# A change to a kernel

A Trainium2 kernel in raw Bass. Each change is traced through the code before it is run; then its result is given, and at the end why.

## The inputs

From the reference program:

~~~python
kernel_name = 'mk_decoder_preln_d4_seqx_r8_040d6f'
~~~

The reference program's inputs, by name, type and shape:

~~~text
x: float32 [8, 128, 128]
ctx_1024: float32 [8, 128, 128]
mask_BxS2_bf1: bool [8, 128]
L0_attn_ln_w: float32 [128]
L0_attn_ln_b: float32 [128]
L0_attn_W_in: float32 [128, 512]
L0_attn_conv_w: float32 [256, 1, 4]
L0_attn_conv_b: float32 [256]
L0_attn_W_xproj: float32 [256, 136]
L0_attn_W_dt: float32 [8, 256]
L0_attn_b_dt: float32 [256]
L0_attn_A_log: float32 [256, 64]
L0_attn_D: float32 [256]
L0_attn_W_out: float32 [256, 128]
L0_xattn_W_q: float32 [128, 128]
L0_xattn_W_kv: float32 [128, 256]
L0_xattn_W_c: float32 [128, 128]
L0_ffn_gate_weight: float32 [8, 128]
L0_ffn_w_gate: float32 [8, 64, 128]
L0_ffn_w_up: float32 [8, 64, 128]
L0_ffn_w_down: float32 [8, 128, 64]
L0_ffn_ws_gate: float32 [128, 128]
L0_ffn_ws_up: float32 [128, 128]
L0_ffn_ws_down: float32 [128, 128]
L1_attn_qkv_w: float32 [384, 128]
L1_attn_qkv_b: float32 [384]
L1_attn_proj_w: float32 [128, 128]
L1_attn_proj_b: float32 [128]
L1_attn_rel_pos_emb: float32 [255, 128]
L1_xattn_W: float32 [128, 256]
L1_xattn_b: float32 [128]
L1_ffn_Wg: float32 [128, 16]
L1_ffn_bg: float32 [16]
L1_ffn_bias: float32 [16]
L1_ffn_W1: float32 [16, 128, 256]
L1_ffn_b1: float32 [16, 256]
L1_ffn_W2: float32 [16, 256, 128]
L1_ffn_b2: float32 [16, 128]
L2_attn_wq: float32 [128, 128]
L2_attn_wk: float32 [128, 32]
L2_attn_wv: float32 [128, 32]
L2_attn_wo: float32 [128, 128]
L2_xattn_w_sim: float32 [384]
L2_xattn_b_sim: float32 [1]
L2_xattn_W_qv: float32 [512, 128]
L2_xattn_b_qv: float32 [128]
L2_ffn_ln1_w: float32 [128]
L2_ffn_ln1_b: float32 [128]
L2_ffn_ln2_w: float32 [128]
L2_ffn_ln2_b: float32 [128]
L2_ffn_Wqkv: float32 [128, 384]
L2_ffn_bqkv: float32 [384]
L2_ffn_Wo: float32 [128, 128]
L2_ffn_bo: float32 [128]
L2_ffn_gate_W: float32 [128, 8]
L2_ffn_fc1_w: float32 [8, 512, 128]
L2_ffn_fc1_b: float32 [8, 512]
L2_ffn_fc2_w: float32 [8, 128, 512]
L2_ffn_fc2_b: float32 [8, 128]
L3_attn_W_attn: float32 [128, 256]
L3_attn_b_attn: float32 [256]
L3_attn_W_k2: float32 [128, 128]
L3_attn_b_k2: float32 [128]
L3_attn_W_proj: float32 [128, 128]
L3_attn_b_proj: float32 [128]
L3_xattn_Wq: float32 [128, 128]
L3_xattn_bq: float32 [128]
L3_xattn_Wk: float32 [128, 128]
L3_xattn_bk: float32 [128]
L3_xattn_Wv: float32 [128, 128]
L3_xattn_bv: float32 [128]
L3_xattn_Wo: float32 [128, 128]
L3_xattn_bo: float32 [128]
L3_ffn_shared_up: float32 [512, 128]
L3_ffn_shared_gate: float32 [512, 128]
L3_ffn_shared_down: float32 [128, 512]
L3_ffn_routed_up: float32 [7, 512, 128]
L3_ffn_routed_gate: float32 [7, 512, 128]
L3_ffn_routed_down: float32 [7, 128, 512]
L3_ffn_router_w: float32 [7, 128]
~~~

## The kernel

This version passes the check below. Parts that the changes do not touch are left out, as marked.

~~~python
from contextlib import ExitStack
import numpy as np
import concourse.bass as bass
from concourse import mybir
F32 = mybir.dt.float32
BF16 = mybir.dt.bfloat16
U8 = mybir.dt.uint8
U32 = mybir.dt.uint32
I32 = mybir.dt.int32
ACT = mybir.ActivationFunctionType
ALU = mybir.AluOpType
AX = mybir.AxisListType
B, S, D = 8, 128, 128
T = B * S
HALF = 512
H, DH = 16, 8
HG = 4
NG = H // HG
EPS = 1e-5
NEG = -1.0e30
BIG = float(2 ** 30)
INNER, STATE, RANK, TAPS = 256, 64, 8, 4
# ... lines 23 to 29 stand in the diff
    def inc(self, instruction):
        instruction.then_inc(self.sem, 1)
# ... lines 32 to 36 left out
    def done(self, engine, instruction):
        engine.wait_ge(self.sem, self.inc(instruction))
# ... lines 39 to 44 left out
class Tally:
    def __init__(self, sem):
        self.sem, self.n, self.base = sem, 0, 0
    def by(self, n):
        self.n += n
        return n
    def at(self, n):
        return self.base + n
class Ring:
    def __init__(self, sem, depth, spare=0):
        self.sem, self.depth, self.spare = sem, depth, spare
# ... lines 56 to 61 left out
    table, at = {}, 0
    for name, n in name_shapes:
        table[name] = (at, n)
        at += n
    return table, at
# ... lines 67 to 73 stand in the diff
         ("L1a_q", D), ("L1a_k", D), ("L1a_v", D), ("L1a_o", D), ("L1a_bq", 1), ("L1a_bk", 1),
         ("L1x_w1", D), ("L1x_w2", D),
# ... lines 76 to 89 left out
SMALL_AT, SMALL_N = layout(SMALL)
ROWS_AT, ROWS_N = layout(ROWS)
class Model:
    def __init__(self, nc, ctx, dram):
        self.nc, self.dram = nc, dram
        self.n_norm = self.n_attn = self.n_tail = self.n_moe = self.n_route = 0
        def sb(name, shape, dt=F32):
            return ctx.enter_context(nc.sbuf_tensor(name, shape, dt))
        def sem(name):
            return ctx.enter_context(nc.semaphore(name))
        self.X = sb("X", [S, B, D])
# ... lines 101 to 105 left out
        self.mamba_pack = sb("mamba_pack", [128, MAMBA_N])
        self.small_pack = sb("small_pack", [128, SMALL_N])
# ... lines 108 to 110 left out
        self.causalb, self.strictb = sb("causalb", [S, S], BF16), sb("strictb", [S, S], BF16)
        self.flipb = sb("flipb", [S, S], BF16)
# ... lines 113 to 120 stand in the diff
        self.masked_cos, self.masked_sin = sb("masked_cos", [D, B, S]), sb("masked_sin", [D, B, S])
        self.q_mask, self.k_mask = sb("q_mask", [128, T], BF16), sb("k_mask", [128, T], BF16)
# ... lines 123 to 126 left out
        self.stored = sem("stored")
# ... lines 128 to 138 left out
        self.w_loaded = [sem(f"w_loaded{e}") for e in range(2)]
        self.up_done = Ring(sem("up_done"), 2)
# ... lines 141 to 149 left out
        self.sb, self.sem = sb, sem
# ... lines 151 to 158 left out
    def w(self, name, rows=slice(0, 128)):
        for table, pack in ((MAMBA_AT, self.mamba_pack), (SMALL_AT, self.small_pack)):
            if name in table:
                at, n = table[name]
                return pack[rows, at:at + n]
        raise KeyError(name)
    def row(self, name):
        at, n = ROWS_AT[name]
        return self.row_pack[:, at:at + n]
def bcast_mid(ap, n):
    return ap.unsqueeze(1).to_broadcast([ap.shape[0], n, ap.shape[1]])
def bcast_last(ap, n):
    return ap.unsqueeze(2).to_broadcast([ap.shape[0], ap.shape[1], n])
def start_stage(nc, m):
    d = m.dram
    with nc.Block() as block:
        @block.sync
        def _(sp):
            sp.dma_start(m.X[:], d["x"]).then_inc(m.loaded_x, 16)
            sp.dma_start(m.mamba_pack[:], d["mamba"]).then_inc(m.loaded_mamba, 16)
# ... lines 179 to 209 left out
class Norm:
    def __init__(self, nc, m, ctx, src, dst, weight=None, bias=None):
# ... lines 212 to 218 left out
        self.ps = ctx.enter_context(nc.psum_tensor(f"norm_ps{n}", [D, T], F32))
    def emit(self, block, complete=None):
        nc, m, n, src, dst, ps = self.nc, self.m, self.n, self.src, self.dst, self.ps
        stats, mv, ve, rstd, weight, bias = self.stats, self.mv, self.ve, self.rstd, self.weight, self.bias
        HB = B // 2
# ... lines 224 to 272 left out
def project(nc, m, jobs):
    with ExitStack() as ctx:
        ps = [ctx.enter_context(nc.psum_tensor(f"proj_ps{m.n_proj}_{i}", [128, HALF], F32)) for i in range(4)]
# ... lines 276 to 282 left out
        def _(pe):
            for u, (j, half) in enumerate(units):
                weights, sources = jobs[j][1:3]
# ... lines 286 to 292 left out
        def _(act):
            for u, (j, half) in enumerate(units):
                out, weights, sources, bias, func = (*jobs[j], None)[:5]
# ... lines 296 to 305 left out
def attention_inputs(nc, m, parts, v_source=None, v_weight=None, v_bias=None, turn=None, fresh=False):
    call = m.n_proj
    slots = 2 if turn else 4
    units = [(j, half) for j in range(len(parts)) for half in range(2)]
    with ExitStack() as ctx:
        ps = [[ctx.enter_context(nc.psum_tensor(f"in_ps{call}_{i}_{k}", [128, HALF], F32))
# ... lines 312 to 385 left out
def attend(nc, m, QT, KT, O, bias, beside=None):
# ... lines 387 to 389 left out
    UNITS = B * NG
    with ExitStack() as ctx:
        sb = lambda name, shape, dt=F32: ctx.enter_context(nc.sbuf_tensor(f"{name}_a{call}", shape, dt))
        ps = lambda name, shape: ctx.enter_context(nc.psum_tensor(f"{name}{call}", shape, F32))
# ... lines 394 to 400 left out
        PO, back = ps("PO", [128, NG, S]), ps("back", [S, NG, 128])
# ... lines 402 to 413 left out
        def _(pe):
# ... lines 415 to 419 left out
            def score(u):
                g, b = u % NG, u // NG
                rows = slice(32 * g, 32 * g + 32)
# ... lines 423 to 433 left out
            def weigh(u):
                g, b = u % NG, u // NG
                pe.wait_ge(m.pt_copied, U0 + u + 1)
                if g == 0 and b >= 1:
                    pe.wait_ge(m.po_copied, B0 + b)
                for j in range(HG):
                    t = nc.tensor.matmul(PO[32 * j:32 * j + 32, g, :], m.V[:, b, g * HG + j, :], PTs[u % 4][:, j, :],
                                         start=True, stop=True)
                t.then_inc(m.weighed, 1)
# ... lines 443 to 504 left out
        def _(act):
# ... lines 506 to 513 left out
            def evacuate(b):
# ... lines 515 to 517 left out
                nc.scalar.activation(POs[b % 2][:], PO[:], ACT.Copy).then_inc(m.po_copied, 1)
# ... lines 519 to 525 left out
def out_project(nc, m, O, weight, bias_row=None, bias_times=1.0, target=None, norm=None):
    Y = m.X if target is None else target
    n = m.n_tail
    m.n_tail += 1
    with ExitStack() as ctx:
        OT = ctx.enter_context(nc.sbuf_tensor(f"OT{n}", [D, T], F32))
        ps = ctx.enter_context(nc.psum_tensor(f"tail_t{n}", [D, T], F32))
        py = ctx.enter_context(nc.psum_tensor(f"tail_y{n}", [S, B, D], F32))
# ... lines 534 to 538 left out
        halves = [slice(0, HALF), slice(HALF, T)]
# ... lines 540 to 552 left out
        def _(act):
            for half in range(2):
                act.wait_ge(m.proj, base_p + half + 1)
                nc.scalar.activation(OT[:, halves[half]], ps[:, halves[half]], ACT.Copy).then_inc(m.evac, 1)
# ... lines 557 to 567 left out
class EarlyWork:
# ... lines 569 to 572 left out
        self.mask = m.O[:].rearrange("p b d -> p (b d)")
    def emit(self, block):
# ... lines 575 to 592 stand in the diff
            nc.vector.tensor_reduce(table[:], m.rel[:].rearrange("p c (h d) -> p c h d", h=H), AX.X,
                                    ALU.add).then_inc(summed, 1)
# ... lines 595 to 602 left out
        def _(act):
            act.wait_ge(m.loaded_rest, 80)
            nc.scalar.activation(mask, m.mask8[:], ACT.Copy).then_inc(widened, 1)
            act.wait_ge(widened, 1)
            nc.scalar.activation(m.q_mask[0:1, :], mask[0:1, :], ACT.Copy)
            nc.scalar.activation(m.k_mask[0:1, :], mask[0:1, :], ACT.Copy, scale=-BIG)
            act.wait_ge(turned, 1)
# ... lines 610 to 616 stand in the diff
            pool.wait_ge(widened, 1)
            pool.wait_ge(m.loaded_small, 16)
            view = mask.rearrange("p (b s) -> p b s", b=B)
            for out, name in ((m.masked_cos, "rope0c"), (m.masked_sin, "rope0s")):
                nc.gpsimd.tensor_tensor(out[:], view, bcast_mid(m.w(name), B), ALU.mult)
            for out, name in ((m.causalb, "causal"), (m.strictb, "strict"), (m.flipb, "flip")):
                nc.gpsimd.tensor_copy(out[:], m.w(name))
            nc.gpsimd.tensor_scalar(m.not_earlierb[:], m.w("causal"), 0.0, -1.0, ALU.is_gt, ALU.add)
def add_products(nc, m, terms, bias_row=None):
    with ExitStack() as ctx:
        py = ctx.enter_context(nc.psum_tensor(f"sum_y{m.n_proj}", [S, B, D], F32))
# ... lines 628 to 652 left out
        sb = lambda name, shape, dt=F32: outer.enter_context(nc.sbuf_tensor(name, shape, dt))
# ... lines 654 to 663 left out
def mamba_inputs(nc, m, u, gate, delta, du, A, A_pairs, D_order, B2, C2, Cz, du_stored):
    with ExitStack() as ctx:
        sb = lambda name, shape, dt=F32: ctx.enter_context(nc.sbuf_tensor(name, shape, dt))
        ps = lambda name, rows=128: ctx.enter_context(nc.psum_tensor(name, [rows, HALF], F32))
# ... lines 668 to 685 left out
        HB = B // 2
        halves = range(2)
        block = ctx.enter_context(nc.Block())
        @block.sync
        def _(sp):
            for h in halves:
                sp.wait_ge(du_ready, h + 1)
                for c in range(IC):
                    rows = m.dram["du_rows"][h * HB:(h + 1) * HB, c, :, :].rearrange("b r t -> r b t")
# ... lines 695 to 815 left out
def mamba_output(nc, m, gate, y):
    W_out = m.w("W_out").rearrange("p (c n) -> p c n", c=IC)
    with ExitStack() as ctx:
        py = ctx.enter_context(nc.psum_tensor("mamba_y", [S, B, D], F32))
        norm = Norm(nc, m, ctx, m.X, m.XN)
        early = EarlyWork(nc, m, ctx, norm.ps)
        gated = m.sem("mamba_gated")
# ... lines 823 to 848 left out
def scan_block(nc, m, u, delta, du, A_pairs, D_order, B2, C2, Cz, du_stored):
    UNITS, PER, DEEP = B * IC, 8, 3
    TILES = UNITS * PER
    with ExitStack() as ctx:
        sb = lambda name, shape, dt=F32: ctx.enter_context(nc.sbuf_tensor(name, shape, dt))
# ... lines 854 to 862 left out
        Y = ctx.enter_context(nc.psum_tensor("Y", [128, 4, 2, PAIRS], F32))
        YT = ctx.enter_context(nc.psum_tensor("YT", [128, 4, S], F32))
        spread_loaded = [m.sem(f"spread_loaded{k}") for k in range(R)]
        multiplied, decayed, fed, scanned, c_placed, summed, sum_copied, sum_turned, y_copied, zeroed = (
# ... lines 867 to 871 left out
        def _(sp):
            rows = m.dram["du_rows"]
# ... lines 874 to 894 left out
        def _(pe):
# ... lines 896 to 925 left out
            def turn_back(n):
# ... lines 927 to 930 left out
                for j in range(2):
                    rows = slice(64 * j, 64 * j + 64)
# ... lines 933 to 947 left out
        def _(act):
            def place_c(b):
                if b:
                    act.wait_ge(summed, IC * b)
                for j in range(2):
                    rows = slice(64 * j, 64 * j + 64)
# ... lines 954 to 961 left out
            def copy_y(n):
                b, c = n // IC, n % IC
                if n == 0:
                    for stored in du_stored:
                        act.wait_ge(stored, 16 * IC)
                act.wait_ge(sum_turned, n + 1)
                nc.scalar.activation(du[:, c, b * S:(b + 1) * S], YT[:, n % 2, :], ACT.Copy).then_inc(y_copied, 1)
# ... lines 969 to 994 left out
class Route:
    def __init__(self, nc, m, ctx, E, weight, kind, comb, rows=(), onehot=None, ps=None):
        self.nc, self.m, self.E, self.weight, self.kind, self.comb, self.rows = nc, m, E, weight, kind, comb, rows
# ... lines 998 to 1001 left out
        sb = lambda name, shape, dt=F32: ctx.enter_context(nc.sbuf_tensor(f"{name}_r{n}", shape, dt))
        self.val, self.eq = sb("val", [S, B, EP]), sb("eq", [S, B, EP])
        self.best, self.index = sb("best", [S, B, 8]), sb("index", [S, B, 8], U32)
        self.indexf, self.wt, self.tmp = sb("indexf", [S, B, 2]), sb("wt", [S, B, 2]), sb("tmp", [S, B])
        self.ps = ps if ps is not None else ctx.enter_context(nc.psum_tensor(f"logits{n}", [S, B, EP], F32))
    def emit(self, block):
        nc, m, n, E, EP, kind, comb = self.nc, self.m, self.n, self.E, self.EP, self.kind, self.comb
        val, eq, best, index, indexf = self.val, self.eq, self.best, self.index, self.indexf
        wt, tmp, ps = self.wt, self.tmp, self.ps
# ... lines 1011 to 1062 left out
                steps.done(dve, nc.vector.tensor_tensor(out, bcast_mid(m.w("iota16")[:, 0:EP], B),
                                                        bcast_last(indexf[:, :, k], EP), ALU.is_equal))
# ... lines 1065 to 1088 left out
def sparse_stage(nc, m, layer, routed, FC, kind, func, weights, source, rows=(), b2=None, gated=False, last=False,
                 residual=None, affine=None):
    E, EP = routed, 16 if routed > 8 else 8
    NB = E + (2 * T - E) // 128
    GROUPS = [range(q, min(q + 4, NB)) for q in range(0, NB, 4)]
    call = m.n_moe
    m.n_moe += 1
# ... lines 1096 to 1106 stand in the diff
        sem = lambda name: m.tally(name)
        onehot = sb("onehot", [S, EP, 16], BF16)
        seen, place, count = sb("seen", [S, N]), sb("place", [S, EP, 16]), sb("count", [S, EP, 16])
# ... lines 1110 to 1120 stand in the diff
        if gated:
            U = [bank(f"U{i}") for i in range(2)]
            silu = [sb(f"silu{i}", [128, HALF]) for i in range(2)]
            shared = sb("shared", [128, WIDTH])
            shared_hid = [m.pos_bias[:].rearrange("p (c x) s -> p c (x s)", c=FC), sb("shared_hid", [128, FC, HALF])[:]]
# ... lines 1126 to 1130 left out
        begun = sem("begun")
        norm = None if last else Norm(nc, m, ctx, m.X, m.XN)
# ... lines 1133 to 1144 stand in the diff
        rank = turned_ps[0]
        four = lambda t: t[:].rearrange("p (j d) -> p j d", j=4)
        halves = [slice(0, B // 2), slice(B // 2, B)]
        cols = lambda half: slice(half * HALF, (half + 1) * HALF)
        block = ctx.enter_context(nc.Block())
        if residual is not None:
            residual_added = sem("residual_added")
            @block.gpsimd
            def _(pool):
                nc.gpsimd.tensor_tensor(m.X[:], m.X[:], residual[:], ALU.add).then_inc(residual_added.sem, residual_added.by(1))
        route.emit(block)
# ... lines 1156 to 1207 stand in the diff
                pe.wait_ge(slots_loaded[q].sem, slots_loaded[q].at(16))
# ... lines 1209 to 1215 stand in the diff
                u = BESIDE + j
                pe.wait_ge(w_loaded[j % DEEP].sem, w_loaded[j % DEEP].at(16 * (j // DEEP + 1)))
# ... lines 1218 to 1224 stand in the diff
                for fc in range(FC if gated else 0):
                    at = slice(fc * 128, (fc + 1) * 128)
                    t = nc.tensor.matmul(U[u % UPS][:, at], W[j % DEEP][:, F + fc * 128:F + (fc + 1) * 128], x,
# ... lines 1228 to 1239 stand in the diff
            def shared_up(u):
                half, fc = u // FC, u % FC
                if u >= UPS:
                    pe.wait_ge(hid_ready.sem, hid_ready.at(u - UPS + 1))
                for ps, at in ((G, fc * 128), (U, F + fc * 128)):
                    t = nc.tensor.matmul(ps[u % UPS][:], shared[:, at:at + 128], m.XNT[:, cols(half)], start=True,
                                         stop=True)
                t.then_inc(up_done.sem, up_done.by(1))
            def shared_to_down(half):
# ... lines 1249 to 1254 left out
                t.then_inc(shared_down.sem, shared_down.by(1))
# ... lines 1256 to 1259 left out
            pe.wait_ge(steps.sem, route.onehot_value)
            chosen = onehot[:].rearrange("p e g -> p (e g)")
            nc.tensor.matmul(rank[:, 0:N], m.onesb[:], chosen, start=True, stop=True)
            nc.tensor.matmul(rank[:, N:2 * N], m.not_earlierb[:], chosen, start=True, stop=True).then_inc(ranked.sem, ranked.by(1))
# ... lines 1264 to 1271 left out
            else:
                pe.wait_ge(comb_ready.sem, comb_ready.at(1))
                for b in range(B):
                    t = nc.tensor.transpose(norm.ps[0:EP, b * S:(b + 1) * S], comb[:, b, :], m.w("ident"))
                    if b % 4 == 3:
                        t.then_inc(comb_turned.sem, comb_turned.by(1))
                for b in range(B):
# ... lines 1279 to 1282 left out
                    if b % 4 == 3:
                        t.then_inc(b2_done.sem, b2_done.by(1))
                pe.wait_ge(begun.sem, begun.at(2))
            turn(0)
            for j in range(NB):
# ... lines 1288 to 1298 stand in the diff
                    act.wait_ge(up_done.sem, up_done.at(u + 1))
                    if u >= 2:
                        act.wait_ge(hid_ready.sem, hid_ready.at(u - 1))
                    nc.scalar.activation(silu[u % 2][:], G[u % UPS][:], func).then_inc(acted.sem, acted.by(1))
            else:
                for half in range(2):
                    act.wait_ge(comb_turned.sem, comb_turned.at(half + 1))
                    nc.scalar.activation(combT[:, cols(half)], norm.ps[0:EP, cols(half)], ACT.Copy
                                         ).then_inc(comb_copied.sem, comb_copied.by(1))
                for j in range(NB):
                    act.wait_ge(up_done.sem, up_done.at(j + 1))
                    if j >= HIDS:
                        act.wait_ge(downed.sem, downed.at(j - HIDS + 1))
                    for fc in range(FC):
                        t = nc.scalar.activation(hid[j % HIDS][:, fc, :], G[j % UPS][:, fc * 128:(fc + 1) * 128], func,
                                                 bias=W[j % DEEP][:, down + F + fc:down + F + fc + 1])
                    t.then_inc(acted.sem, acted.by(1))
# ... lines 1316 to 1321 stand in the diff
            steps.done(dve, nc.vector.scalar_tensor_tensor(
                out=count[:], in0=bcast_mid(iota, EP), scalar=128.0, in1=bcast_last(seen3[:, :, 15], 16), op0=ALU.mult,
                op1=ALU.is_lt))
            steps.done(dve, nc.vector.tensor_reduce(blocks[:], count[:], AX.X, ALU.add))
            steps.done(dve, nc.vector.tensor_tensor_scan(ends[:], m.run_on[:, 256:256 + EP], blocks[:], 0.0, ALU.mult,
# ... lines 1327 to 1334 left out
            nc.vector.tensor_copy(slot_i[:], slot[:]).then_inc(placed.sem, placed.by(1))
            steps.done(dve, nc.vector.tensor_tensor(past[:], bcast_last(m.w("iota128")[0:1, 0:NB], EP),
                                                    bcast_mid(ends[0:1, :], NB), ALU.is_ge))
            steps.done(dve, nc.vector.tensor_reduce(expert[:], past[:], AX.X, ALU.add))
            nc.vector.tensor_scalar(expert_i[:], expert[:], float(E - 1), None, ALU.min).then_inc(listed.sem, listed.by(1))
            def gate(u, out):
                dve.wait_ge(acted.sem, acted.at(u + 1))
                nc.vector.tensor_tensor(out, silu[u % 2][:], U[u % UPS][:], ALU.mult).then_inc(hid_ready.sem, hid_ready.by(1))
# ... lines 1343 to 1358 stand in the diff
                source = Y if gated else G
                nc.vector.tensor_tensor(x, x, four(source[half]), ALU.add).then_inc(begun.sem, begun.by(1))
            if gated:
# ... lines 1362 to 1366 left out
            else:
# ... lines 1368 to 1371 left out
                nc.vector.tensor_tensor(comb[:], comb[:], part[:], ALU.add).then_inc(comb_ready.sem, comb_ready.by(1))
# ... lines 1373 to 1377 left out
            for j in range(NB):
                if gated:
                    if j >= HIDS:
                        dve.wait_ge(downed.sem, downed.at(j - HIDS + 1))
# ... lines 1382 to 1399 stand in the diff
                for half in range(2):
# ... lines 1401 to 1403 left out
def ffn0_stage(nc, m):
    C, EC = 5, 4
# ... lines 1406 to 1408 left out
    with ExitStack() as ctx:
        sb = lambda name, shape, dt=F32: ctx.enter_context(nc.sbuf_tensor(f"{name}_f0", shape, dt))
        comb, combT = sb("comb", [S, B, 8]), sb("combT", [128, T])
        hid, up = sb("hid", [128, C, T]), sb("up", [128, C, T])
        wg, wu, wd = (m.w(f"L0f_{k}") for k in "gud")
        at = lambda c: slice(c * 128, (c + 1) * 128)
        hid_ready, spread_done, spread_used = (m.sem(n) for n in ("f0_hidden", "f0_spread", "f0_spread_used"))
        with ExitStack() as inner:
            psum = lambda name: [inner.enter_context(nc.psum_tensor(f"{name}_f0_{i}", [128, HALF], F32))
                                 for i in range(2)]
            G, U, P = psum("G"), psum("U"), psum("P")
            route = Route(nc, m, inner, 8, m.w("L0f_router"), "sigmoid", comb[:])
# ... lines 1421 to 1428 left out
            def _(pe):
                for u, (c, half) in enumerate(units):
# ... lines 1431 to 1435 left out
                    if u == 5:
                        pe.wait_ge(m.dve_steps.sem, route.comb_value)
# ... lines 1438 to 1449 left out
            def _(act):
                for u, (c, half) in enumerate(units):
                    act.wait_ge(m.proj, base_p + u + 1)
                    nc.scalar.activation(hid[:, c, cols(half)], G[u % 2][:], ACT.Silu)
                    nc.scalar.activation(up[:, c, cols(half)], U[u % 2][:], ACT.Copy).then_inc(m.evac, 1)
# ... lines 1455 to 1475 left out
def cross_attention0(nc, m):
    m.V = m.sb("V", [S, B, H, 32])
    m.pos_parts = [m.sb(f"pos_part{k}", [S, H, S], BF16) for k in range(3)]
    with ExitStack() as ctx:
        sb = lambda name, shape, dt=F32: ctx.enter_context(nc.sbuf_tensor(f"{name}_x0", shape, dt))
        QT, KT = sb("QT", [D, T]), sb("KT", [D, T])
        four = lambda a: (lambda half: a[:, half * (B // 2):(half + 1) * (B // 2), :])
# ... lines 1483 to 1490 left out
                m.pool_steps.done(pool, nc.gpsimd.tensor_tensor(m.pos_bias[:], bcast_mid(m.w("causal_flip"), H),
                                                                m.pos_bias[:], ALU.subtract))
# ... lines 1493 to 1502 left out
        sb = lambda name, shape, dt=F32: ctx.enter_context(nc.sbuf_tensor(f"{name}_a1", shape, dt))
# ... lines 1504 to 1513 left out
def ffn1_stage(nc, m):
    sparse_stage(nc, m, "L1f", 16, 2, "softmax_two", ACT.Relu, m.dram["L1f_w"], m.XN,
                 rows=(m.row("L1f_bg"), m.row("L1f_bias")), b2=m.w("L1f_b2", slice(0, 16)))
def attention2(nc, m):
    with ExitStack() as ctx:
        sb = lambda name, shape, dt=F32: ctx.enter_context(nc.sbuf_tensor(f"{name}_a2", shape, dt))
# ... lines 1520 to 1525 left out
def bidirectional2(nc, m):
    with ExitStack() as outer:
        sb = lambda name, shape, dt=F32: outer.enter_context(nc.sbuf_tensor(f"{name}_x2", shape, dt))
# ... lines 1529 to 1533 left out
        steps = m.dve_steps
        halves = [slice(0, HALF), slice(HALF, T)]
# ... lines 1536 to 1634 left out
        sb = lambda name, shape, dt=F32: ctx.enter_context(nc.sbuf_tensor(f"{name}_b2", shape, dt))
# ... lines 1636 to 1645 left out
        sb = lambda name, shape, dt=F32: ctx.enter_context(nc.sbuf_tensor(f"{name}_a3", shape, dt))
# ... lines 1647 to 1672 left out
                nc.vector.scalar_tensor_tensor(out=m.O[:], in0=O2[:], scalar=m.w("row1"), in1=m.O[:], op0=ALU.mult,
                                               op1=ALU.add)
    out_project(nc, m, m.O, m.w("L3a_o"), m.row("L3a_bo"), bias_times=2.0)
def autocorrelation3(nc, m):
    steps = m.dve_steps
    TOP = 4
    with ExitStack() as outer:
        sb = lambda name, shape, dt=F32: outer.enter_context(nc.sbuf_tensor(f"{name}_x3", shape, dt))
# ... lines 1681 to 1684 left out
        indexf, wt, one = sb("indexf", [128, TOP]), sb("wt", [128, TOP]), sb("one", [128, 1])
# ... lines 1686 to 1717 left out
                    steps.done(dve, nc.vector.tensor_scalar(out[:], m.w("iota128"), indexf[:, k:k + 1], wt[:, k:k + 1],
                                                            ALU.is_equal, ALU.mult))
# ... lines 1720 to 1746 left out
def autocorrelation_inputs(nc, m, transforms):
    with ExitStack() as ctx:
# ... lines 1749 to 1760 left out
        def _(pe):
            def linear(k):
                source = m.XNT if k == 0 else m.CT
# ... lines 1764 to 1795 left out
def build(nc, dram, stages):
    with ExitStack() as ctx:
# ... lines 1798 to 1802 left out
        with nc.Block() as block:
            @block.sync
            def _(sp):
                if stages < 3:
                    sp.wait_ge(m.bias_loaded, 16)
                if stages < N_STAGES:
                    for half in range(2):
                        bs = slice(half * (B // 2), (half + 1) * (B // 2))
                        sp.dma_start(dram["out"][:, bs, :], m.X[:, bs, :]).then_inc(m.stored, 16)
                sp.wait_ge(m.stored, 32)
# ... lines 1813 to 1815 left out
def pack(table, total, arrays, rows=128):
    out = np.zeros((rows, total), np.float32)
    for name, (at, n) in table.items():
# ... lines 1819 to 1821 left out
def host_arrays(i):
# ... lines 1823 to 1828 left out
    row, at = 32 * g + 8 * q + 4 * j + r, 64 * j + 32 * (g // 2) + 8 * q + 4 * (g % 2) + r
# ... lines 1830 to 1848 left out
    a["head_mask"] = np.where(p[:, None] // DH % HG == np.arange(HG), -(float(DH) ** -0.5), 0.0).astype(np.float32)
    a["causal"] = np.where(t[None, :] > t[:, None], -NEG, 0.0).astype(np.float32)
    a["flip"], a["causal_flip"] = a["ident"][::-1], a["causal"][::-1]
    a["strict"] = np.where(t[None, :] >= t[:, None], -NEG, 0.0).astype(np.float32)
# ... lines 1853 to 1858 stand in the diff
    a["rope0c"] = np.cos(ang0).T[d // 2]
    a["rope0s"] = np.sin(ang0).T[d // 2] * np.where(d % 2, 1, -1)[:, None]
    w2 = (1.0 / 10000.0 ** (np.arange(DH // 2, dtype=np.float32) / (DH // 2))).astype(np.float32)
    ang2 = np.arange(S, dtype=np.float32)[:, None] * w2
# ... lines 1863 to 1871 left out
    both = np.where((f == 0) | (f == S // 2), 1.0, 2.0)[:, None] / S
# ... lines 1873 to 1879 left out
    halves = p // DH * DH + (d + DH // 2) % DH
# ... lines 1881 to 1916 left out
def big_arrays(i):
# ... lines 1918 to 1922 left out
    out = {
# ... lines 1924 to 1926 left out
        "L2f_w": np.concatenate([i["L2_ffn_fc1_w"].transpose(0, 2, 1),
                                 by_chunks(i["L2_ffn_fc2_w"].transpose(0, 2, 1)),
                                 by_chunks(i["L2_ffn_fc1_b"][:, :, None])], axis=2),
    }
# ... lines 1931 to 1936 stand in the diff
    from concourse.bass_utils import run_bass_kernel_spmd
    i = {k: np.asarray(v) for k, v in inputs.items()}
# ... lines 1939 to 1949 left out
    dram = {name: nc.dram_tensor(name, list(v.shape), mybir.dt.from_np(v.dtype), kind="ExternalInput").ap()
# ... lines 1951 to 1958 stand in the diff
    return np.ascontiguousarray(np.asarray(result.results[0]["out"]).transpose(1, 0, 2))
~~~

## The check

Each version is built for the chip and then run in the instruction-level simulator with its race detector on. The run must end, and the outputs must be finite and agree with the reference within bounds. A version can fail by a data race, a semaphore race, a deadlock, NaN or inf, wrong values, a read of memory that it has not written, or a refusal by the build. The simulator fills memory that was never written with NaN and refuses most reads of bytes that still belong to an earlier tile.

## Change 1, to the kernel above

~~~diff
--- before.py
+++ after.py
@@ -23,7 +23,8 @@
 IC = INNER // 128
 FREQ = S // 2 + 1
 PAIRS, QUADS = 64, 16
-MOST_BLOCKS = 31
+ROW = D + 2
+BLOCKS = {"L1f": 31, "L2f": 23, "L3f": 22}
 class Steps:
     def __init__(self, sem):
         self.sem, self.n, self.i, self.k = sem, 0, None, 0
@@ -67,7 +68,7 @@
 MAMBA = [("ident", 128), ("ln_w", 1), ("ln_b", 1), ("W_in", 2 * INNER), ("conv_w", IC * TAPS), ("conv_b", IC),
          ("W_xproj", IC * (RANK + 4 * STATE)), ("W_dt", INNER), ("b_dt", IC), ("A_log", IC * STATE), ("Dskip", IC),
          ("W_out", IC * D), ("pair_rows", 2 * QUADS), ("order", 128), ("alternate", 128)]
-SMALL = [("head_mask", HG), ("causal", S), ("strict", S), ("flip", S), ("causal_flip", S), ("row1", 1), ("iota16", 16), ("iota128", 128),
+SMALL = [("head_mask", HG), ("causal", S), ("strict", S), ("flip", S), ("causal_flip", S), ("row1", 1), ("iota16", 16), ("iota128", 128), ("numbers", 16),
          ("rope0c", S), ("rope0s", S), ("rope2c", S), ("rope2s", S),
          ("L0x_q", D), ("L0x_qs", D), ("L0x_k", D), ("L0x_ks", D), ("L0x_v", D), ("L0x_o", D),
          ("L0f_router", 8), ("L0f_g", 640), ("L0f_u", 640), ("L0f_d", 640), ("L0f_sel", 512),
@@ -113,8 +114,8 @@
         self.causal = lambda g, b: [(self.identb[:], bcast_mid(self.causalb[:], HG))]
         self.strict = lambda g, b: [(self.identb[:], bcast_mid(self.strictb[:], HG))]
         self.onesb, self.not_earlierb = sb("onesb", [S, S], BF16), sb("not_earlierb", [S, S], BF16)
-        self.zeros, self.run_on = sb("zeros", [128, D]), sb("run_on", [128, 17 * 16])
-        self.slots_zeroed = sem("slots_zeroed")
+        self.run_on = sb("run_on", [128, 17 * 16])
+        self.slots_set = sem("slots_set")
         self.rel = sb("rel", [128, 2, D])
         self.pos_bias = sb("pos_bias", [S, H, S])
         self.mask8 = sb("mask8", [128, T], U8)
@@ -575,18 +576,18 @@
         nc, m, table, tableT, mask, ps = self.nc, self.m, self.table, self.tableT, self.mask, self.ps
         summed, turned, copied, stored = (m.sem(n) for n in ("table_summed", "table_turned", "table_copied",
                                                              "table_stored"))
-        widened, zeros_ready = m.sem("mask_widened"), m.sem("zeros_ready")
+        widened = m.sem("mask_widened")
         tab = m.dram["rel_table"]
         @block.sync
         def _(sp):
-            sp.wait_ge(zeros_ready, 1)
-            sp.dma_start(m.dram["slots_x"].rearrange("(j p) d -> p j d", p=128), bcast_mid(m.zeros[:], MOST_BLOCKS)
-                         ).then_inc(m.slots_zeroed, 16)
             sp.wait_ge(copied, 1)
             sp.dma_start(tab, tableT[:]).then_inc(stored, 16)
             sp.wait_ge(stored, 16)
             sp.dma_start(m.pos_bias[:], bass.AP(tab.tensor, tab.offset, [[1, S], [2 * S, H], [1, S]])
                          ).then_inc(m.bias_loaded, 16)
+            for layer in ("L1f", "L2f", "L3f"):
+                slots = m.dram[f"slots_{layer}"]
+                sp.dma_start(slots, m.dram["slots"][0:slots.shape[0], :]).then_inc(m.slots_set, 16)
         @block.vector
         def _(dve):
             dve.wait_ge(m.loaded_rest, 80)
@@ -610,7 +611,6 @@
             nc.scalar.activation(tableT[:], ps, ACT.Copy).then_inc(copied, 1)
         @block.gpsimd
         def _(pool):
-            nc.gpsimd.memset(m.zeros[:], 0.0).then_inc(zeros_ready, 1)
             nc.gpsimd.memset(m.onesb[:], 1.0)
             m.pool_steps.done(pool, nc.gpsimd.memset(m.run_on[:], 1.0))
             nc.gpsimd.memset(m.run_on[:, 0:16 * 16].rearrange("p (e g) -> p e g", g=16)[:, :, 0], 0.0)
@@ -1096,11 +1096,13 @@
     F = FC * 128
     down = 2 * F if gated else F
     WIDTH = down + F + (0 if gated else FC)
-    DEEP, UPS, HIDS = 3, (2 if gated else 3), 3
+    UPS, HIDS, LAG = (2, 3, 1) if gated else (3, 4, 2)
     TURNS = 2 if gated else 1
+    XTS = 3
     BESIDE = 2 * FC if gated else 0
     N = EP * 16
-    slots_x, slots_y = (m.dram[name][0:NB * 128, :] for name in ("slots_x", "slots_y"))
+    slots = m.dram[f"slots_{layer}"]
+    results = m.dram["results"][0:2 * T + NB * 128, :]
     with ExitStack() as ctx:
         sb = lambda name, shape, dt=F32: ctx.enter_context(nc.sbuf_tensor(f"{name}_s{call}", shape, dt))
         bank = lambda name: ctx.enter_context(nc.psum_tensor(f"{name}_s{call}", [128, HALF], F32))
@@ -1110,11 +1112,14 @@
         blocks, ends, first = sb("blocks", [S, EP]), sb("ends", [S, EP]), sb("first", [S, EP])
         slot, slot_i = sb("slot", [S, 16]), sb("slot_i", [S, 16], I32)
         past, expert, expert_i = sb("past", [1, NB, EP]), sb("expert", [1, NB]), sb("expert_i", [1, NB], I32)
-        W = [sb(f"W{i}", [128, WIDTH]) for i in range(DEEP)]
+        dead = [m.mamba_pack[:, 128:], m.small_pack[:, SMALL_AT["L0x_q"][0]:SMALL_AT[f"{layer}_router"][0]]]
+        W = [space[:, i * WIDTH:(i + 1) * WIDTH] for space in dead for i in range(space.shape[1] // WIDTH)]
+        W += [sb(f"W{i}", [128, WIDTH])[:] for i in range(2)]
+        DEEP = len(W)
         hid = [sb(f"hid{i}", [128, FC, 128]) for i in range(HIDS)]
-        xs, XT = sb("xs", [128, NB, D]), sb("XT", [D, NB * 128])
-        ys = xs
-        back = sb("back", [S, 16, D])
+        rows_out = sb("rows_out", [S, 2, B, ROW])
+        xs, XT = sb("xs", [128, NB, ROW]), [sb(f"XT{i}", [D, HALF]) for i in range(XTS)]
+        back = sb("back", [S, 2, B, D])
         G = [bank(f"G{i}") for i in range(UPS)]
         turned_ps = [bank(f"turned{i}") for i in range(TURNS)]
         Y = [bank(f"Y{i}") for i in range(2)]
@@ -1133,12 +1138,13 @@
         route = Route(nc, m, ctx, E, m.w(f"{layer}_router"), kind, None, rows, onehot,
                       Y[0][:, 0:B * EP].rearrange("p (b e) -> p b e", b=B))
         ranked, placed, listed, scattered = (sem(n) for n in ("ranked", "placed", "listed", "scattered"))
+        numbered, copied_out, weight_set = sem("numbered"), sem("copied_out"), sem("weight_set")
         slots_loaded = [sem(f"slots_loaded{q}_") for q in range(len(GROUPS))]
         w_loaded = [sem(f"w_loaded{i}_") for i in range(DEEP)]
         turned, turned_copied, up_done, acted, hid_ready = (
             sem(n) for n in ("turned", "turned_copied", "up_done", "acted", "hid_ready"))
-        downed, y_copied, y_stored = (sem(n) for n in ("downed", "y_copied", "y_stored"))
-        gathered = [sem(f"gathered{b}_") for b in range(B)]
+        downed, y_weighed, returned = (sem(n) for n in ("downed", "y_weighed", "returned"))
+        brought = [sem(f"brought{half}_") for half in range(2)]
         combined = sem("combined")
         hidden = hid_ready if gated else acted
         steps = m.dve_steps
@@ -1156,52 +1162,50 @@
         @block.sync
         def _(sp):
             def fetch(j):
+                e = sp.value_load(expert_i[0:1, j:j + 1], min_val=0, max_val=E - 1)
                 if j >= DEEP:
                     sp.wait_ge(downed.sem, downed.at(j - DEEP + 1))
-                e = sp.value_load(expert_i[0:1, j:j + 1], min_val=0, max_val=E - 1)
-                sp.dma_start(W[j % DEEP][:], weights[bass.ds(e, 1)].squeeze(0)).then_inc(w_loaded[j % DEEP].sem, w_loaded[j % DEEP].by(16))
-            def store(q):
-                js = GROUPS[q]
-                sp.wait_ge(y_copied.sem, y_copied.at(q + 1))
-                out = slots_y[js[0] * 128:(js[-1] + 1) * 128, :].rearrange("(j p) d -> p j d", p=128)
-                sp.dma_start(out, ys[:, js[0]:js[-1] + 1, :]).then_inc(y_stored.sem, y_stored.by(16))
+                sp.dma_start(W[j % DEEP], weights[bass.ds(e, 1)].squeeze(0)).then_inc(w_loaded[j % DEEP].sem, w_loaded[j % DEEP].by(16))
             if gated:
                 sp.dma_start(shared[:], weights[E]).then_inc(shared_loaded.sem, shared_loaded.by(16))
             sp.wait_ge(listed.sem, listed.at(1))
-            for j in range(DEEP):
+            for j in range(min(DEEP, NB)):
                 fetch(j)
             sp.wait_ge(scattered.sem, scattered.at(16 * 16))
             for q, js in enumerate(GROUPS):
-                rows = slots_x[js[0] * 128:(js[-1] + 1) * 128, :].rearrange("(j p) d -> p j d", p=128)
+                rows = slots[js[0] * 128:(js[-1] + 1) * 128, :].rearrange("(j p) d -> p j d", p=128)
                 sp.dma_start(xs[:, js[0]:js[-1] + 1, :], rows).then_inc(slots_loaded[q].sem, slots_loaded[q].by(16))
-            stored = 0
             for j in range(DEEP, NB):
                 fetch(j)
-                if j % 4 == 3 and j >= 7:
-                    store(stored)
-                    stored += 1
-            for q in range(stored, len(GROUPS)):
-                store(q)
+            sp.wait_ge(returned.sem, returned.at(16 * NB))
+            for half in range(2):
+                for k in range(2):
+                    rows = m.dram["results"][k * T + half * HALF:k * T + (half + 1) * HALF, :]
+                    sp.dma_start(back[:, k, halves[half], :], rows.rearrange("(b t) d -> t b d", t=S)
+                                 ).then_inc(brought[half].sem, brought[half].by(16))
             if last:
                 for half in range(2):
-                    sp.wait_ge(combined.sem, combined.at(4 * half + 4))
+                    sp.wait_ge(combined.sem, combined.at(half + 1))
                     sp.dma_start(m.dram["out"][:, halves[half], :], m.X[:, halves[half], :]).then_inc(m.stored, 16)
         @block.gpsimd
         def _(pool):
-            pool.wait_ge(m.slots_zeroed, 16)
+            nc.gpsimd.tensor_copy(rows_out[:, :, :, D].bitcast(I32), m.w("numbers").rearrange("p (k b) -> p k b", k=2)
+                                  ).then_inc(numbered.sem, numbered.by(1))
+            pool.wait_ge(m.slots_set, 48)
+            pool.wait_ge(numbered.sem, numbered.at(1))
+            pool.wait_ge(copied_out.sem, copied_out.at(2))
+            pool.wait_ge(weight_set.sem, weight_set.at(1))
             pool.wait_ge(placed.sem, placed.at(1))
             for b in range(B):
                 for k in range(2):
                     g = k * B + b
-                    nc.gpsimd.indirect_dma_start(slots_x, bass.IndirectOffsetOnAxis(ap=slot_i[:, g:g + 1], axis=0),
-                                                 source[:, b, :], None).then_inc(scattered.sem, scattered.by(16))
-            pool.wait_ge(y_stored.sem, y_stored.at(16 * len(GROUPS)))
-            for b in range(B):
-                for k in range(2):
-                    g = k * B + b
-                    nc.gpsimd.indirect_dma_start(back[:, g, :], None, slots_y,
-                                                 bass.IndirectOffsetOnAxis(ap=slot_i[:, g:g + 1], axis=0)
-                                                 ).then_inc(gathered[b].sem, gathered[b].by(16))
+                    nc.gpsimd.indirect_dma_start(slots, bass.IndirectOffsetOnAxis(ap=slot_i[:, g:g + 1], axis=0),
+                                                 rows_out[:, k, b, :], None).then_inc(scattered.sem, scattered.by(16))
+            for j in range(NB):
+                pool.wait_ge(y_weighed.sem, y_weighed.at(j + 1))
+                number = xs[:, j, D:D + 1].bitcast(I32)
+                nc.gpsimd.indirect_dma_start(results, bass.IndirectOffsetOnAxis(ap=number, axis=0), xs[:, j, 0:D], None
+                                             ).then_inc(returned.sem, returned.by(16))
         @block.tensor
         def _(pe):
             def turn(q):
@@ -1209,7 +1213,7 @@
                 if q >= TURNS:
                     pe.wait_ge(turned_copied.sem, turned_copied.at(q - TURNS + 1))
                 for j in GROUPS[q]:
-                    t = nc.tensor.transpose(turned_ps[q % TURNS][:, j % 4 * 128:(j % 4 + 1) * 128], xs[:, j, :],
+                    t = nc.tensor.transpose(turned_ps[q % TURNS][:, j % 4 * 128:(j % 4 + 1) * 128], xs[:, j, 0:D],
                                             m.w("ident"))
                 t.then_inc(turned.sem, turned.by(1))
             def up(j):
@@ -1218,7 +1222,7 @@
                 pe.wait_ge(turned_copied.sem, turned_copied.at(j // 4 + 1))
                 if u >= UPS:
                     pe.wait_ge(hidden.sem, hidden.at(u - UPS + 1))
-                x = XT[:, j * 128:(j + 1) * 128]
+                x = XT[j // 4 % XTS][:, j % 4 * 128:(j % 4 + 1) * 128]
                 for fc in range(FC):
                     at = slice(fc * 128, (fc + 1) * 128)
                     t = nc.tensor.matmul(G[u % UPS][:, at], W[j % DEEP][:, at], x, start=True, stop=True)
@@ -1228,12 +1232,11 @@
                                          start=True, stop=True)
                 t.then_inc(up_done.sem, up_done.by(1))
             def to_down(j):
-                q = j // 4
                 pe.wait_ge(hidden.sem, hidden.at(BESIDE + j + 1))
-                if j % 4 == 0 and q >= 2:
-                    pe.wait_ge(y_copied.sem, y_copied.at(q - 1))
+                if j >= 2:
+                    pe.wait_ge(y_weighed.sem, y_weighed.at(j - 1))
                 for fc in range(FC):
-                    t = nc.tensor.matmul(four(Y[q % 2])[:, j % 4, :], hid[j % HIDS][:, fc, :],
+                    t = nc.tensor.matmul(Y[j % 2][:, 0:D], hid[j % HIDS][:, fc, :],
                                          W[j % DEEP][:, down + fc * 128:down + (fc + 1) * 128],
                                          start=(fc == 0), stop=(fc == FC - 1))
                 t.then_inc(downed.sem, downed.by(1))
@@ -1288,11 +1291,14 @@
                 up(j)
                 if j % 4 == 1 and j // 4 + 1 < len(GROUPS):
                     turn(j // 4 + 1)
-                if j >= 1:
-                    to_down(j - 1)
-            to_down(NB - 1)
+                if j >= LAG:
+                    to_down(j - LAG)
+            for j in range(NB - LAG, NB):
+                to_down(j)
         @block.scalar
         def _(act):
+            for k in range(2):
+                nc.scalar.activation(rows_out[:, k, :, 0:D], source[:], ACT.Copy).then_inc(copied_out.sem, copied_out.by(1))
             m.load_table(act, func)
             if gated:
                 for u in range(BESIDE + NB):
@@ -1316,6 +1322,8 @@
         @block.vector
         def _(dve):
             iota = m.w("iota16")
+            nc.vector.tensor_copy(rows_out[:, :, :, D + 1], route.wt[:].rearrange("p b k -> p k b")
+                                  ).then_inc(weight_set.sem, weight_set.by(1))
             seen3 = seen[:].rearrange("p (e g) -> p e g", g=16)
             dve.wait_ge(ranked.sem, ranked.at(1))
             steps.done(dve, nc.vector.tensor_tensor_scan(seen[:], m.run_on[:, 0:N], rank[:, 0:N], 0.0, ALU.mult, ALU.add))
@@ -1343,16 +1351,18 @@
             def copy_turned(q):
                 n = len(GROUPS[q]) * 128
                 dve.wait_ge(turned.sem, turned.at(q + 1))
-                out, in_ = XT[:, q * HALF:q * HALF + n], turned_ps[q % TURNS][:, 0:n]
+                if q >= XTS:
+                    dve.wait_ge(up_done.sem, up_done.at(BESIDE + 4 * (q - XTS + 1)))
+                out, in_ = XT[q % XTS][:, 0:n], turned_ps[q % TURNS][:, 0:n]
                 if affine is None:
                     t = nc.vector.tensor_copy(out, in_)
                 else:
                     t = nc.vector.tensor_scalar(out, in_, affine[0], affine[1], ALU.mult, ALU.add)
                 t.then_inc(turned_copied.sem, turned_copied.by(1))
-            def copy_y(q):
-                js = GROUPS[q]
-                dve.wait_ge(downed.sem, downed.at(js[-1] + 1))
-                nc.vector.tensor_copy(ys[:, js[0]:js[-1] + 1, :], four(Y[q % 2])[:, 0:len(js), :]).then_inc(y_copied.sem, y_copied.by(1))
+            def weigh(j):
+                dve.wait_ge(downed.sem, downed.at(j + 1))
+                nc.vector.tensor_scalar(xs[:, j, 0:D], Y[j % 2][:, 0:D], xs[:, j, D + 1:D + 2], None,
+                                        ALU.mult).then_inc(y_weighed.sem, y_weighed.by(1))
             def begin(half, done):
                 dve.wait_ge(done.sem, done.at(half + 1))
                 x = m.X[:, halves[half], :]
@@ -1382,18 +1392,16 @@
                     gate(BESIDE + j, hid[j % HIDS][:].rearrange("p c s -> p (c s)"))
                 if j % 4 == 1 and j // 4 + 1 < len(GROUPS):
                     copy_turned(j // 4 + 1)
-                if j >= 1 and j % 4 == 0:
-                    copy_y(j // 4 - 1)
-            copy_y(len(GROUPS) - 1)
+                if j >= LAG + 1:
+                    weigh(j - LAG - 1)
+            for j in range(NB - LAG - 1, NB):
+                weigh(j)
         def combine(dve, half):
-            for b in range(half * (B // 2), (half + 1) * (B // 2)):
-                x = m.X[:, b, :]
-                dve.wait_ge(gathered[b].sem, gathered[b].at(32))
-                weigh = lambda k: nc.vector.scalar_tensor_tensor(
-                    out=x, in0=back[:, k * B + b, :], scalar=route.wt[:, b, k:k + 1], in1=x, op0=ALU.mult, op1=ALU.add)
-                steps.done(dve, weigh(0))
-                weigh(1).then_inc(combined.sem, combined.by(1))
-            return combined.sem, combined.at(4 * half + 4)
+            dve.wait_ge(brought[half].sem, brought[half].at(32))
+            x = m.X[:, halves[half], :]
+            steps.done(dve, nc.vector.tensor_tensor(x, x, back[:, 0, halves[half], :], ALU.add))
+            nc.vector.tensor_tensor(x, x, back[:, 1, halves[half], :], ALU.add).then_inc(combined.sem, combined.by(1))
+            return combined.sem, combined.at(half + 1)
         if last:
             @block.vector
             def _(dve):
@@ -1853,6 +1861,7 @@
     a["row1"] = (t[:, None] > 0).astype(np.float32)
     a["iota16"] = np.tile(np.arange(16, dtype=np.float32), (128, 1))
     a["iota128"] = np.tile(np.arange(128, dtype=np.float32), (128, 1))
+    a["numbers"] = (np.arange(16) * 128 + p[:, None]).astype(np.float32)
     w0 = (1.0 / 10000.0 ** (np.arange(1, DH + 1, 2, dtype=np.float32) / DH)).astype(np.float32)
     ang0 = np.arange(1, S + 1, dtype=np.float32)[:, None] * w0
     d = p % DH
@@ -1931,6 +1940,8 @@
     gate, up, down = (np.concatenate([i[f"L3_ffn_routed_{n}"], i[f"L3_ffn_shared_{n}"][None]]).transpose(0, 2, 1)
                       for n in ("gate", "up", "down"))
     out["L3f_w"] = np.concatenate([gate, up, by_chunks(down)], axis=2)
+    out["slots"] = np.zeros((max(BLOCKS.values()) * 128, ROW), np.float32)
+    out["slots"].view(np.int32)[:, D] = 2 * T + np.arange(len(out["slots"]))
     return {k: np.ascontiguousarray(v) for k, v in out.items()}
 def kernel(**inputs):
     import concourse.bacc as bacc
@@ -1951,8 +1962,9 @@
             for name, v in arrays.items()}
     dram["rel_table"] = nc.dram_tensor("rel_table", [H, 2 * S], F32, kind="Internal").ap()
     dram["du_rows"] = nc.dram_tensor("du_rows", [B, IC, 128, S], F32, kind="Internal").ap()
-    for name in ("slots_x", "slots_y"):
-        dram[name] = nc.dram_tensor(name, [MOST_BLOCKS * 128, D], F32, kind="Internal").ap()
+    for layer, blocks in BLOCKS.items():
+        dram[f"slots_{layer}"] = nc.dram_tensor(f"slots_{layer}", [blocks * 128, ROW], F32, kind="Internal").ap()
+    dram["results"] = nc.dram_tensor("results", [2 * T + max(BLOCKS.values()) * 128, D], F32, kind="Internal").ap()
     dram["out"] = nc.dram_tensor("out", [S, B, D], F32, kind="ExternalOutput").ap()
     build(nc, dram, N_STAGES)
     result = run_bass_kernel_spmd(nc, [arrays], core_ids=[0])
~~~

### Trace

1. Hunks in order.
- `ROW = 130`; `BLOCKS` 31, 23, 22.
- `"numbers"` (16 columns) joins SMALL.
- `zeros` and `slots_zeroed` go; `slots_set` comes.
- EarlyWork: three DRAM copies `slots` to `slots_{layer}`, each +16 on `slots_set`; the zero fill goes.
- The `zeros` memset goes.
- `UPS, HIDS, LAG`, `XTS = 3`, `slots`, `results`.
- `W` becomes slices of `mamba_pack` and `small_pack` plus two tensors; `rows_out`, a wider `xs`, a ring `XT`, `back`.
- New tallies `numbered`, `copied_out`, `weight_set`, `y_weighed`, `returned`, `brought`.
- Sync: `value_load` before the wait, `store` gone, loads of `back`. Pool: scatter of `rows_out`, scatter to `results`.
- `turn` reads `xs[:, j, 0:D]`; `up` reads the ring; `to_down` writes `Y[j % 2]`, lagging by LAG.
- Scalar copies `source` into `rows_out`; vector copies `route.wt`.
- `copy_turned` waits on `up_done`; `weigh` replaces `copy_y`; `combine` per half.
- Host: `numbers`, `slots`, DRAM tensors.

2. Sizes. L1f: NB = 16 + 2032 // 128 = 31, matching BLOCKS. E = 8 gives 8 + 15 = 23; 22 fits E = 7 or 6. `results` has 2048 + 31·128 = 6016 rows. Real numbers are `g*128 + p`, with g = k·8 + b, so row = k·T + b·128 + t, below 2048. The read `results[k*T + half*HALF ...]` as `(b t) d` uses the same order. Padding numbers are 2048 + slot row, below 2048 + NB·128, and unique. Every token has two slots, so all 2048 rows are written before `returned.at(16 * NB)`, which is the full count.

3. `slots_set`. Pool waits for 48, the total of three DMAs. The Trainium skill, "DMA: Bandwidth & Descriptors", states that only the full increment means the data landed; 48 is full. Each layer has its own slots tensor, so padding rows keep weight 0, data 0 and an unused number.

4. PSUM for L1f: G 3, turned 1, Y 2, `norm_ps` [128, 1024] fp32 2 banks: 8, as before. LAG and HIDS add no bank.

5. `rows_out` writers. Column 128 comes from Pool, columns 0:128 from scalar, column 129 from vector: disjoint bytes. Pool waits `numbered` 1, `copied_out` 2, `weight_set` 1 and `placed` 1 before the scatter, so all 130 columns are written. Does the copy of `route.wt` follow its writer? It is the first vector instruction after `route.emit`, with no wait of its own. The vector writes of `wt` are not printed: lines 1011 to 1062 are left out, so the last write's wait is not visible. The Trainium skill, "VectorE: DVE Perf Modes", warns that a same-engine read after write needs a semaphore; the old code read `wt` in `combine`. The point stays open.

6. Scalar reads `source` with no wait. In L1f `source` is `m.XN`, written in an earlier block; the old scatter read it with no wait for it either, and the block end is what orders this hand-over. With `residual`, Pool writes `m.X` and reads `residual`; a `source` equal to `residual` is read against read. Which tensors the L2f call passes is left out.

7. The dead space. `dead[0]` starts after `ident` (128 columns), which `turn` still reads. MAMBA_N = 128+1+1+512+8+2+528+256+2+128+2+256+32+128+128 = 2112, leaving 1984 columns. L1f WIDTH = 256+256+2 = 514: 3 slices, ending at column 1670. `ln_w` and `ln_b` are overwritten; their readers sit with the mamba stage by name, and the lines are left out. `dead[1]` runs from `L0x_q` to the layer's router, so `iota16`, `iota128`, `numbers`, the masks and the rope tables lie before it. For L1f it holds L0x (768), L0f (8+1920+512) and L1a, L1x (about 770): about 3978 columns, 7 slices, DEEP about 12. Are L1f's own `b2`, or `affine` for a later layer, inside the range? Lines 76 to 89 are left out; the printed order puts each router after the layer's earlier weights. For L1f those earlier readers ran in closed blocks.

8. Weight ring, DEEP = 12. `fetch(12)` waits `downed` 1 before overwriting W[0]. `downed` 1 follows `to_down(0)`, which waited `hidden` 1, so the bias read by scalar is finished too. `value_load` moved above that wait reads `expert_i`, ordered by `listed`. `up(j)` waits 16·(j // DEEP + 1) on a semaphore with one DMA in flight. `fetch(12)` needs `to_down(0)`, issued after `up(2)`, which needs only early fetches: no cycle. Semaphores: roughly 12 + 8 + 2 + 20 tallies by name, against eight `gathered` removed; the total cannot be formed.

9. Tensor and vector loops, L1f (LAG 2, UPS 3, HIDS 4). Tensor: up0, up1, turn1, up2, down0, up3, down1, up4, down2. Vector: copy_turned1 at j=1, weigh0 at j=3, weigh1 at j=4, copy_turned2 at j=5. `to_down(2)` waits `y_weighed` 1; weigh0 needs `downed` 1: met. At j=5 tensor issues turn2, then down3, waiting `y_weighed` 2 (weigh1, vector j=4, ahead of copy_turned2). Scalar j=4 waits `downed` 1 before reusing hid[0]. Last: down29, down30 wait weigh27 and weigh28; the vector tail covers 28, 29, 30, and j=30 gave weigh27. All 31 weighs occur.

10. `Y[j % 2]` banks. `to_down(j)` waits weigh(j−2), the last reader of that bank; weigh(j−1) reads the other bank. `down0` and `down1` overwrite Y after the logits and the shared part: tensor waits `begun.at(2)` in the printed branch; the gated branch is left out and has the same first use of Y[0]; Y[1] is now first written at j=1 rather than j=4, still after `begun`.

11. `XT` ring. `copy_turned(3)` overwrites XT[0] after `up_done` BESIDE + 4, that is up0 to up3. `copy_turned(7)` waits for 20, covering group 4 (16 to 19), which shares slot 1. Correct.

12. `weigh(j)` overwrites `xs[:, j, 0:D]`. The transpose read of group j // 4 is ordered through `turned`, `turned_copied` and `downed`. The load of column 129 reaches vector by `slots_loaded`, tensor, `downed`. Pool's index read of column 128 follows `y_weighed`. Gated case, LAG 1: vector gate2 waits `acted`, then weigh0; tensor up2, down1, up3, down2 waiting weigh0. Gate2 needs up2, which needs gate0; no cycle. Gate3 waits `downed` 1.

13. `results` across layers. The next layer's scatter follows block ends, and `combine` waited `brought` 32 on two DMAs, the full count. `begin` writes `m.X` earlier on vector with `begun`; `combine` is many instructions later, after a wait. In `last`, `combined.at(half + 1)` matches one increment per half. Non-gated padding: result times weight 0 is finite. The scatter destination `results` is partly unwritten at first, but it is only written there; the rows read back are all written.

14. Operands. Pool's copy converts fp32 integers below 2048 into an int32 view, SBUF only. `tensor_scalar` has one PSUM input and an SBUF pointer scalar: legal. Integer bit patterns in column 128 travel only by DMA. SBUF for L1f: `XT` shrinks from 15.5 to 6 KiB, `W` loses one buffer, `rows_out` adds 8320 bytes, hid adds 1 KiB: no net growth.

15. Weighing. No printed line gives a certain fault. The open points rest on omitted lines: the `wt` read of step 5, the dead ranges of step 7. The riskiest new access that the print decides is the overwrite of `Y[j % 2]`, closed by `pe.wait_ge(y_weighed.sem, y_weighed.at(j - 1))`. A race on `wt` is the likeliest alternative. The forecast is a pass.

Verdict before the run: it passes the check (chance of passing: 62 in 100).

### Result

The version passed the check. It also gave the right result on a Trainium2 chip.

## Why change 1 passed

A near version failed with a data race:

~~~text
PsumBankConflict: PSUM bank conflict (core 0): DVE READ(Y0_s0) and the earlier PE WRITE(Y0_s0) both use PSUM bank 4, partitions 0-31, and nothing orders them: the earlier instruction is PE instruction #4272 and engine DVE is only synchronized with PE instructions through #4268.
Prior Instruction I-8993 :  PE Matmult out=[dt.float32@Y0_s0_set+128:[[512, 128], [1, 128]]] in=[dt.float32@mamba_pack_set+1026:[[2112, 128], [1, 128]], dt.float32@hid1_s0_set+128:[[256, 128], [1, 128]]] start_tensor_calc=False stop_tensor_calc=True tile_size=(128, 128) tile_position=(0, 0)  update:S[moe_downed]++1
[cut]
~~~

From that version to this one:

~~~diff
--- before.py
+++ after.py
@@ -1233,10 +1233,9 @@
                 t.then_inc(up_done.sem, up_done.by(1))
             def to_down(j):
-                q = j // 4
                 pe.wait_ge(hidden.sem, hidden.at(BESIDE + j + 1))
-                if j >= 8:
-                    pe.wait_ge(y_weighed.sem, y_weighed.at(j - 7))
+                if j >= 2:
+                    pe.wait_ge(y_weighed.sem, y_weighed.at(j - 1))
                 for fc in range(FC):
-                    t = nc.tensor.matmul(four(Y[q % 2])[:, j % 4, :], hid[j % HIDS][:, fc, :],
+                    t = nc.tensor.matmul(Y[j % 2][:, 0:D], hid[j % HIDS][:, fc, :],
                                          W[j % DEEP][:, down + fc * 128:down + (fc + 1) * 128],
                                          start=(fc == 0), stop=(fc == FC - 1))
@@ -1363,5 +1362,5 @@
             def weigh(j):
                 dve.wait_ge(downed.sem, downed.at(j + 1))
-                nc.vector.tensor_scalar(xs[:, j, 0:D], four(Y[j // 4 % 2])[:, j % 4, :], xs[:, j, D + 1:D + 2], None,
+                nc.vector.tensor_scalar(xs[:, j, 0:D], Y[j % 2][:, 0:D], xs[:, j, D + 1:D + 2], None,
                                         ALU.mult).then_inc(y_weighed.sem, y_weighed.by(1))
             def begin(half, done):
~~~

The riskiest place is `Y`, where vector now reads one block's result while tensor writes the next. `to_down(j)` writes `Y[j % 2][:, 0:D]`, so `weigh(j - 1)` reads the other bank. The wait `y_weighed.at(j - 1)` holds the write until `weigh(j - 2)`, that bank's last reader, has finished.

The near version packed four blocks into one bank, `four(Y[q % 2])[:, j % 4, :]`, and waited only on `j - 7`, which guards addresses, not banks. I-8993 is the second matmul of `to_down(1)`: output `Y0_s0_set+128`, input `hid1`, weights at 128 + 514 + 256 + 128 = 1026. The reader is likely `weigh(0)`, on columns 0:128. It waited only for `downed` 1, which fits #4268: two `up(3)` and two `to_down(1)` matmuls follow, ending at #4272.

The rule comes from the message and from the Trainium skill, "PSUM — Partial Sum Buffer": two engines may not use one bank and quadrant at once, even on disjoint columns, and colliding reads return wrong data. The old kernel also packed four blocks per bank, but `copy_y` waited for the group's last `downed`. The near version on a chip: not run.

The trace in hindsight. Step 10 decided it: the write waits for the bank's last reader, and `weigh(j - 1)` reads the other bank. The message confirms the 2112 of step 7 as the row stride of `mamba_pack`.

Step 2 is false in "22 fits E = 7 or 6": 6 + 2042 // 128 = 21, while 7 + 2041 // 128 = 22.

Steps 5, 6, 7, 8 and the gated part of step 10 rested on left-out lines, and DEEP = 12 was an estimate. The pass settles, for the checker, the `route.wt` copy, the unwaited read of `source`, the reused pack ranges and the semaphore total. The separate chip run also gave the right result.

To carry over. When a change makes vector drain a PSUM result per block instead of per group, check for each read which matmuls can be writing the same bank at that moment, even at other columns. A wait that only guards address reuse does not order them.
